# A change to a kernel

A Trainium2 kernel in raw Bass. Each change is traced through the code before it is run; then its result is given, and at the end why.

## The inputs

From the reference program:

~~~python
kernel_name = 'mk_gnn_preln_d4_gnn_r8_c96fd2'
~~~

The reference program's inputs, by name, type and shape:

~~~text
x: float32 [12500, 96]
src: int32 [200000]
dst: int32 [200000]
edge_attr_96: float32 [200000, 96]
L0_gnn_W0: float32 [2, 96, 96]
L0_gnn_b0: float32 [2, 96]
L0_gnn_W1: float32 [2, 96, 96]
L0_gnn_b1: float32 [2, 96]
L0_gnn_W2: float32 [2, 192, 96]
L0_gnn_b2: float32 [2, 96]
L1_gnn_W: float32 [96, 96]
L1_gnn_b: float32 [96]
L2_gnn_W1: float32 [96, 96]
L2_gnn_b1: float32 [96]
L2_gnn_W2: float32 [96, 96]
L2_gnn_b2: float32 [96]
L2_gnn_W3: float32 [96, 96]
L2_gnn_b3: float32 [96]
L3_gnn_Wm1: float32 [192, 96]
L3_gnn_bm1: float32 [96]
L3_gnn_Wm2: float32 [96, 96]
L3_gnn_bm2: float32 [96]
L3_gnn_Wu1: float32 [192, 96]
L3_gnn_bu1: float32 [96]
L3_gnn_Wu2: float32 [96, 96]
L3_gnn_bu2: float32 [96]
~~~

## The kernel

This version passes the check below. Parts that the changes do not touch are left out, as marked.

~~~python
from contextlib import ExitStack
import concourse.bass as bass
from concourse import mybir
F32 = mybir.dt.float32
I32 = mybir.dt.int32
I16 = mybir.dt.int16
F16 = mybir.dt.float16
BF16 = mybir.dt.bfloat16
FP8 = mybir.dt.float8e4
U8 = mybir.dt.uint8
ALU = mybir.AluOpType
ACT = mybir.ActivationFunctionType
AX = mybir.AxisListType.X
N, D = 12500, 96
E = 200000
NT = 98
NPAD = NT * 128
P = 128
TPG = 8
GE = P * TPG
GROUPS = -(-E // GE)
LAST = E - GE
MASKED = (GROUPS * GE - E) // TPG
TAIL = (GROUPS - 1) * GE
TAIL_TILES, TAIL_ROWS = -(-(E - TAIL) // P), (E - TAIL) % P
SHORT = 16 * (TPG - TAIL_TILES)
TAIL_WHOLE = TAIL + (E - TAIL) // P * P
WIN = 128
EXTRA = (N - 1) // WIN
SPLIT = 55
DB = 57
DG = 113
HEAD, SKIP = DB - SPLIT, DG - 108
GG = GROUPS - DG
DT = DG * TPG
TURNS, SLOTS, SIDE = 11, 8, 5
AC = 7
ACW = NT // AC * WIN
LOADS = ((0, 4), (4, 3))
LOADED = [m for m, n in LOADS]
FAR = -1.0e6
EPS = 1e-5
COUNT_MAX = 15.5
WN = 4
WPB = WIN // WN
WINDOWS = DB * WPB
BATCHES = -(-WINDOWS // P)
MW = NT * WN
ROW = 16
T2_ROWS = DT * P // ROW + 1
T2_BODY = T2_ROWS // ROW * ROW - ROW
QUADS = WPB // 4
BUILD_B = (1, 5, 7)
RING = 8
FIRST_BUILD = 14
CLEAR_AT = (0, 6400, 7957, 9514, 11071, N + WIN)
CONSTANTS = 8 + len(CLEAR_AT) - 1
PREPARE_AT = {32 * c - 22: c for c in range(1, BATCHES)}
SETUP_FD = 8
SETUP_ROWS = SETUP_FD + 7
SETUP_T = SETUP_ROWS + 2 + BATCHES + 2
SETUP_EXTRA = SETUP_T + 3 + 18 + 4
SETUP_ROWI = SETUP_EXTRA + 2 + 6
SETUP_TURNED = SETUP_ROWI + 1
SETUP_DONE = SETUP_TURNED + 6 + 3 + 3 + 2 + 4 + 4 + 2 + 7
COUNTED = SETUP_DONE + 4
DEGREES = COUNTED + 5 + 3
PIECES_FIRST, PIECES_TENTHS = 10, 48
def pieces_before(t):
    if t <= SKIP:
        return 0
    return min(DB * AC, PIECES_FIRST + (t - 1 - SKIP) * PIECES_TENTHS // 10)
PLACE = 4
FIRST_QUAD = HEAD * QUADS
FIRST_GROUP_QUAD = FIRST_QUAD + 5 * SKIP
LISTS_AT = {1 + 3 * n: n for n in range(12)}
TURN_BATCH_AT = {32 * c - 21 + (FIRST_GROUP_QUAD - 32 * c + 24) % 5 + 5 * n: (c, n) for c in range(1, BATCHES) for n in range(2)}
LEAD = 5
PW, PQ = 3 * D + 2, 3 * D
TURN_AT = 3
HALVES, UNITS = 2, 2 * TURNS
UNIT_AT = 4
LATE = 3
FOURS = NT // 4
UT = 5
def unit_slots():
    slots, free = {}, 0
    for u in range(TURNS - 1):
        done = (HEAD + SIDE * (u + 1)) * AC + TURN_AT + 1
        first = max(free, next(t for t in range(TURNS * SLOTS) if pieces_before(t + 1) >= done))
        second = max(first + 4, (u + 1) * SLOTS + UNIT_AT)
        slots[0, u], slots[1, u] = first, second
        free = second + 3
    return slots
UNIT_SLOTS = unit_slots()
def units_in(t):
    return [(half, u, t - UNIT_SLOTS[half, u]) for u in range(TURNS - 1) for half in range(HALVES)
            if 0 <= t - UNIT_SLOTS[half, u] < 4]
PHASES = ("in", "l0a", "l0b", "l1", "l2a", "l2b", "l2c")
PRODUCT_AFTER = {"l0b": 1, "l1": 1, "l2a": 1, "l2b": 1, "l2c": 1}
PER = {"uns": (0, 1, 1, 0, 0, 0, 0), "ags": (0, 1, 1, 1, 1, 1, 1), "hts": (0, 1, 1, 0, 0, 0, 0), "out": (0, 1, 1, 1, 1, 1, 1),
       "clr": (0, 1, 1, 0, 0, 0, 1), "xc": (1, 1, 2, 1, 0, 0, 1), "sq": (1, 1, 2, 1, 0, 0, 1),
       "var": (1, 1, 2, 1, 0, 0, 1), "sd": (1, 1, 2, 1, 0, 0, 1), "read": (0, 1, 1, 1, 1, 1, 1),
       "chain": (3, 3, 7, 5, 1, 1, 6), "h": (1,) * 7, "hi": (1,) * 7, "r1": (1,) * 7, "mid": (1,) * 7, "lo": (1,) * 7, "tab": (1,) * 7, "par": (0, 1, 1, 1, 1, 1, 0),
       "tr": (0, 0, 0, 1, 1, 1, 1), "ev": (0, 0, 0, 1, 1, 1, 1), "pq": (0,) * 6 + (1,), "pqc": (0,) * 6 + (1,),
       "xl": (0, 0, 1, 1, 0, 0, 1), "res": (0, 0, 1, 1, 0, 0, 1), "ht": (0,) * 6 + (1,), "q": (0,) * 6 + (1,)}
def build(nc, t, out):
    ctx = ExitStack()
    with ctx:
        def sb(name, shape, dt=F32):
            return ctx.enter_context(nc.sbuf_tensor(name, shape, dt))
        def sem(name):
            return ctx.enter_context(nc.semaphore(name))
        def dram(name, shape):
            return nc.dram_tensor(name, shape, F32, kind="Internal").ap()
        tables = [dram(f"table{k}", (P, NT * D)) for k in range(2)]
        table_rows = [table.rearrange("p (j f) -> (p j) f", f=D) for table in tables]
        qtable = nc.dram_tensor("qtable", (NPAD + WIN, PQ), BF16, kind="Internal").ap()
        degs = dram("degs", (1, NPAD))
        xres = dram("xres", (P, NT * D))
        hturned = dram("hturned", (D, NPAD))
        newparts = [nc.dram_tensor(f"newparts{k}", (P, NT * PQ), BF16, kind="Internal").ap() for k in range(2)]
        part_rows = [parts.rearrange("p (j q) -> (p j) q", q=PQ) for parts in newparts]
        t2 = nc.dram_tensor("t2", (T2_ROWS, 2 * P), I32, kind="Internal").ap()
        dpad = nc.dram_tensor("dpad", (1, 3 * P), I32, kind="Internal").ap()
        amat = nc.dram_tensor("amat", (DB * P * NT * WIN, 1), U8, kind="Internal").ap()
        amat_rows = amat.rearrange("(r n) a -> r (n a)", n=NT * WIN)
        AGG = sb("AGG", [D + 1, N + WIN])
        PARTS = sb("PARTS", [P, NT * PW], BF16)
        SRC = sb("SRC", [P, (GROUPS + 1) * TPG], I32)
        REL = sb("REL", [P, (GROUPS + 1) * TPG])
        GF = sb("GF", [P, PLACE * TPG * (D + 1)])
        G = GF[:, :].rearrange("p (k i f) -> p k i f", k=PLACE, i=TPG)
        GP0 = GF[:, 0:TPG * PW].bitcast(BF16).rearrange("p (k i q) -> p k i q", k=2, i=TPG)
        IDX = sb("IDX", [P, 2, TPG], I32)
        QW = sb("QW", [P, PLACE, PQ], BF16)
        work = sb("work", [P, 11720])
        UW, NW = UT * D, UT * P
        XC = work[:, 5376:5376 + UW]
        SQ = work[:, 5856:5856 + UW]
        H = work[:, 6336:6336 + UW]
        HTS = work[0:D + 1, 6816:6816 + NW]
        NPT = work[:, 7456:7456 + UT * PQ // 2].bitcast(BF16)
        XL = work[:, 8176:8176 + UW]
        FREE3 = sb("FREE3", [P, 2944])
        AGS = [FREE3[0:D + 1, 2304:2304 + NW], work[0:D + 1, TPG * WIN:TPG * WIN + NW]]
        GW = TPG * PQ // 2
        GP = [place.bitcast(BF16).rearrange("p (i q) -> p i q", i=TPG) for place in (
            GF[:, 0:GW], GF[:, GW:2 * GW], work[:, 8656:8656 + GW], work[:, 8656 + GW:8656 + 2 * GW])]
        XIN = [work[:, k * UW:(k + 1) * UW] for k in range(4)]
        RIN = work[:, 2048:2048 + UW]
# ... lines 152 to 206 left out
        CM = sb("CM", [P, DB])
# ... lines 208 to 269 left out
        e_pre = sem("e_pre")
# ... lines 271 to 274 left out
        e_rows = [sem(f"e_rows{k}") for k in range(PLACE)]
        f_oh, f_sum, f_acc = (sem(n) for n in ("f_oh", "f_sum", "f_acc"))
# ... lines 277 to 279 left out
        f_rows = [sem(f"f_rows{k}") for k in range(PLACE)]
# ... lines 281 to 325 left out
        def place_of(g):
            return (g + SKIP) % PLACE
        def landed(g, passes=0):
            every = -(-(GG - g % PLACE) // PLACE)
            return (passes * every + g // PLACE + 1) * 16 * TPG
# ... lines 331 to 371 left out
        def _(sp):
# ... lines 373 to 441 left out
            def new_parts(a):
                with sp.If(fast > 0):
                    for k in range(2):
                        sp.wait_ge(a_st[k], 16 * ((DB + 1 - k) // 2))
                    sp.wait_ge(S["par"], prev16(S, "par", a, UNITS - 3))
                    for m in range(AC):
                        sp.wait_ge(d_mm, a * DB * AC + m + 1)
                        if m not in (3, 6):
                            load_parts(a, (m,))
                        for first, n in LOADS:
                            if m == first + n - 1:
                                load_pieces(0, a * DB, first, n)
# ... lines 454 to 471 left out
            for b in range(DB):
# ... lines 473 to 478 left out
            with sp.If(fast > 0):
                sp.wait_ge(f_acc, 2 + GG)
                sp.wait_ge(d_add, 1 + DB)
# ... lines 482 to 489 left out
            for a in range(1, 6):
                if a > 1:
                    new_parts(a)
                with sp.If(fast > 0):
                    with sp.Fori(1, DB) as d:
                        load_block(d, a * DB)
# ... lines 496 to 500 left out
            def table_window(g, k, reused=True):
                if reused:
                    sp.wait_ge(e_pre, g * 2 - 6)
# ... lines 504 to 553 left out
                    if units:
                        out_rows(o - 1)
                        turned_rows(o)
                for g in range(GROUPS - 8, GROUPS):
                    if g + 2 < GROUPS:
                        destinations(g + 2, min((g + 2) * GE, LAST), g % 4)
                        table_window(g + 2, (g + 2) % 4)
                    edge_loads(g, min(g * GE, LAST), g % 4)
                if units:
                    out_rows(FOURS - 2)
                    turned_rows(FOURS - 1)
            for name in ("tab", "q", "ht", "res"):
                sp.wait_ge(S[name], 16 * done(S, name, 6))
            sp.sem_inc(z_st, 16)
            with sp.If(fast > 0):
                edge_network(True)
            with sp.Else():
                edge_network(False)
                with sp.If(n_extra > 0):
                    sp.wait_ge(e_acc, 2 + GROUPS)
                    with sp.Fori(0, EXTRA) as j:
                        sp.wait_ge(x_acc, j + (6 * EXTRA + 1))
                        base = load(sp, ET.SP, XI[0:1, bass.ds(j + P, 1)], N - 1)
                        row = load(sp, ET.SP, XI[0:1, bass.ds(j + 2 * P, 1)], LAST)
                        sp.dma_start(ATTR[0], attributes(row)).then_inc(x_ld, 16)
                        sp.dma_start(QW[:, 0, :], qtable[bass.ds(base, WIN), :]).then_inc(x_ld, 16)
                turned_rows(0)
                with sp.Fori(0, FOURS - 1) as f:
                    out_rows(f)
                    turned_rows(f + 1)
            out_rows(FOURS - 1)
            turned_rows(FOURS)
            out_rows(FOURS)
            sp.dma_start(out[N - N % P:N, :], HF[0:N % P, D:2 * D]).then_inc(z_st, 16)
            sp.wait_ge(z_st, 16 * (FOURS + 3))
        @block.gpsimd
        def _(pool):
            pool.memset(QW[:, :, :], 0.0).then_inc(s_const, 1)
            pool.memset(ones[:, :], 1.0).then_inc(s_const, 1)
            pool.iota(IOI[:, 0:MW], pattern=[[1, MW]], base=0, channel_multiplier=0).then_inc(s_const, 1)
            pool.iota(IOI[:, MW:MW + 1], pattern=[[1, 1]], base=0, channel_multiplier=1).then_inc(s_const, 1)
            pool.memset(ident[:, :], 0.0).then_inc(s_const, 1)
            pool.memset(epsc[:, :], EPS).then_inc(s_const, 1)
            pool.memset(zcol[:, :], 0.0).then_inc(s_const, 1)
            pool.wait_ge(s_const, 7)
            pool.affine_select(out=ident[:, :], in_=ident[:, :], compare_op=ALU.not_equal, fill=1.0,
                               base=0, pattern=[[-1, P]], channel_multiplier=1).then_inc(s_const, 1)
            tile_rows = t["dst"][0:DT * P].rearrange("(r k) -> r k", k=P)
            pool.wait_ge(s_dv, SETUP_T)
            for c in range(BATCHES):
                pool.indirect_dma_start(DR[:, c, :].bitcast(I32), None, tile_rows,
                                        bass.IndirectOffsetOnAxis(ap=TI[:, c:c + 1], axis=0)).then_inc(s_rb, 16)
            def window_rows(c):
                if c:
                    pool.wait_ge(b_tr, 2 * c)
                pool.indirect_dma_start(RB[:, :], None, t2,
                                        bass.IndirectOffsetOnAxis(ap=ROWI[:, c:c + 1], axis=0)).then_inc(s_rb, 16)
            pool.wait_ge(s_dv, SETUP_ROWI)
            pool.wait_ge(s_t2, 64)
            window_rows(0)
            pool.wait_ge(s_ready, 1)
            n_extra = load(pool, ET.Pool, NX[0:1, 0:1], EXTRA)
            def gather(a, k, i, landed):
                pool.indirect_dma_start(G[:, k, i, 0:D], None, table_rows[a % 2],
                                        bass.IndirectOffsetOnAxis(ap=IDX[:, k, i:i + 1], axis=0)).then_inc(landed, 16)
            def group(a, k, when, idx, landed):
                pool.wait_ge(idx, when)
                pool.nop(nofuse=True)
                for i in range(TPG):
                    gather(a, k, i, landed)
            def extras(a):
                with pool.If(n_extra > 0):
                    with pool.Fori(0, EXTRA) as j:
                        group(a, 0, j + (a * EXTRA + 1), x_idx, x_rows[a // 4])
            def first_tile(g, i):
                tile = (DG + g) * TPG + i
                pool.indirect_dma_start(GP0[:, g % 2, i, 0:PQ], None, part_rows[0],
                                        bass.IndirectOffsetOnAxis(ap=SRC[:, tile:tile + 1], axis=0)
                                        ).then_inc(f_rows[place_of(g)], 16)
            def gather_tile(a, k, tile, i, landed):
                pool.indirect_dma_start(G[:, k, i, 0:D], None, table_rows[a % 2],
                                        bass.IndirectOffsetOnAxis(ap=SRC[:, tile:tile + 1], axis=0)).then_inc(landed, 16)
            def rows_of(a, g, i):
                if i == 0 and (a or g > 1):
                    pool.wait_ge(f_sum, a * GG + g - 1 if a else g + 1)
                if a == 0:
                    first_tile(g, i)
                else:
                    tile = (DG + g) * TPG + i
                    pool.indirect_dma_start(GP[place_of(g)][:, i, :], None, part_rows[a % 2],
                                            bass.IndirectOffsetOnAxis(ap=SRC[:, tile:tile + 1], axis=0)
                                            ).then_inc(f_rows[place_of(g)], 16)
            def tiles_of(g, groups):
                return TPG if g < groups - 1 else TAIL_TILES
            def first_aggregation():
                window_rows(1)
                pool.wait_ge(s_parts, 16 * UNITS)
                pool.wait_ge(s_src, 7)
                c = 2
                for g in range(GG):
                    while c < BATCHES and 5 * g + FIRST_GROUP_QUAD + 21 >= 32 * c:
                        window_rows(c)
                        c += 1
                    for i in range(tiles_of(g, GG)):
                        rows_of(0, g, i)
            def all_groups(a):
                with pool.Fori(0, GROUPS // 2) as i:
                    for k in range(2):
                        group(a, k, i * 2 + (a * GROUPS + k + 1), a_idx, a_rows[a // 4][k])
                extras(a)
            def aggregation(a):
                if a == 1:
                    with pool.If(fast == 0):
                        pool.wait_ge(R["tab"], 16 * done(R, "tab", 1))
                with pool.If(fast > 0):
                    if a == 1:
                        for k in range(2):
                            pool.wait_ge(a_st[k], 16 * ((DB + 1 - k) // 2))
                    pool.wait_ge(S["par"], 16 * done(S, "par", a))
                    pool.nop(nofuse=True)
                    for g in range(GG):
                        for i in range(tiles_of(g, GG)):
                            rows_of(a, g, i)
                with pool.Else():
                    pool.wait_ge(S["tab"], 16 * done(S, "tab", a))
                    pool.nop(nofuse=True)
                    all_groups(a)
            def edge_network():
                pool.wait_ge(S["tab"], 16 * done(S, "tab", 6))
                pool.nop(nofuse=True)
                for g in range(GROUPS):
                    if g >= PLACE:
                        pool.wait_ge(e_pre, 2 * (g - PLACE + 1))
                    for n in range(tiles_of(g, GROUPS)):
                        gather_tile(6, g % PLACE, g * TPG + n, n, e_rows[g % PLACE])
                extras(6)
            first_aggregation()
            pool.wait_ge(s_fast, 1)
            fast = load(pool, ET.Pool, FAST[0:1, 0:1], 1)
            with pool.If(fast == 0):
                pool.wait_ge(f_sum, 2 + GG)
                pool.memset(G[:, :, :, D:D + 1], 1.0).then_inc(s_const, 1)
                pool.wait_ge(s_const, CONSTANTS + 1)
                pool.wait_ge(S["tab"], 16 * done(S, "tab", 0))
                pool.nop(nofuse=True)
                all_groups(0)
            for a in range(1, 6):
                aggregation(a)
            edge_network()
        @block.scalar
        def _(act):
            def load_in(v):
                t0, n, _ = tiles(v % 2, v // 2)
                if v >= 4:
                    act.wait_ge(S["xc"], this(S, "xc", 0, v - 4))
                whole_tiles = min(n, N // P - t0)
                act.dma_start(u3(XIN[v % 4], whole_tiles), rows_dram(t["x"], t0, whole_tiles)).then_inc(n_in[v % 4], 16)
                if whole_tiles < n:
                    act.dma_start(XIN[v % 4][0:N % P, whole_tiles * D:(whole_tiles + 1) * D],
                                 t["x"][N - N % P:N, :]).then_inc(n_xt, 16)
            for v in range(4):
                load_in(v)
            for name in ("ags", "hts", "clr", "sq", "sd", "hi", "mid"):
                act.sem_inc(S[name], 1)
                act.sem_inc(R[name], 1)
            for name in ("tab", "par"):
                act.sem_inc(S[name], 16)
                act.sem_inc(R[name], 16)
            for name in ("xl", "res", "ht", "q"):
                act.sem_inc(S[name], 16)
            act.sem_inc(S["ev"], 1)
            act.wait_ge(s_const, 8)
            def clear_sums(n):
                c0, c1 = CLEAR_AT[n], CLEAR_AT[n + 1]
                act.activation(AGG[:, c0:c1], zcol[0:D + 1, 0:1].to_broadcast([D + 1, c1 - c0]), ACT.Copy
                               ).then_inc(s_const, 1)
            clear_sums(0)
            def copy_turned_parts(s, phase, half, u):
                t0, n, v = tiles(half, u)
                hts, at_banks = buffers(phase, half, u)[3], banks(phase, half, u)
                act.wait_ge(s["uns"], this(s, "uns", phase, v))
                act.wait_ge(s["out"], before(s, "out", phase, half, u))
                act.nop(nofuse=True)
                last = act.activation(hts[0:D, 0:min(n, 4) * P], PS[0:D, at_banks[1], 0:min(n, 4) * P], ACT.Copy)
                if n > 4:
                    last = act.activation(hts[0:D, 4 * P:n * P], turned_at(at_banks, 4), ACT.Copy)
                last.then_inc(s["hts"], 1)
            def stage(s, phase, half, u):
                t0, n, v = tiles(half, u)
                act.wait_ge(s["out"], before(s, "out", phase, half, u))
                act.nop(nofuse=True)
                act.activation(buffers(phase, half, u)[7][:, 0:n * P], AGG[:, bass.ds(t0 * P, n * P)], ACT.Copy
                               ).then_inc(s["ags"], 1)
            def clear(s, phase, half, u):
                t0, n, v = tiles(half, u)
                if PHASES[phase] in ("l0a", "l0b", "l2c"):
                    act.wait_ge(s["ags"], this(s, "ags", phase, v))
                    act.nop(nofuse=True)
                    act.activation(AGG[0:D, bass.ds(t0 * P, n * P)], zcol[0:D, 0:1].to_broadcast([D, n * P]),
                                   ACT.Copy).then_inc(s["clr"], 1)
            def square(s, phase, half, u, part=0):
                _, n, v = tiles(half, u)
                xc, sq = buffers(phase, half, u)[0:2]
                act.wait_ge(s["xc"], stat(s, "xc", phase, half, u, part))
                act.activation(sq[:, 0:n * D], xc[:, 0:n * D], ACT.Square).then_inc(s["sq"], 1)
            def root(s, phase, half, u, part=0):
                _, n, v = tiles(half, u)
                cols = buffers(phase, half, u)[8]
                unbiased = part == 0 and PHASES[phase] in ("l0a", "l0b")
                act.wait_ge(s["var"], stat(s, "var", phase, half, u, part))
                act.activation(cols[2][:, 0:n], cols[1][:, 0:n], ACT.Sqrt, bias=0.0 if unbiased else epsc[:, 0:1],
                               scale=1.0 / (D - 1) if unbiased else 1.0 / D).then_inc(s["sd"], 1)
            def store_rows(s, phase, half, u):
                t0, n, v = tiles(half, u)
                h, xl = (buffers(phase, half, u)[k] for k in (2, 5))
                if PHASES[phase] == "l2c":
# ... lines 770 to 941 left out
            def place_quad(q):
                b = q // QUADS
                if b >= DB:
# ... lines 945 to 958 left out
            def first_pass():
                at_r = {0: (0, stage_clear), 1: (0, copy_turned_parts), 4: (0, square), 6: (0, root),
                        8: (0, rows_and_first), 10: (0, second_part), 12: (0, store_parts)}
                for q in range(DB * QUADS):
# ... lines 963 to 973 left out
                act.wait_ge(d_add, 1 + DB)
                act.wait_ge(f_acc, 2 + GG)
# ... lines 976 to 989 left out
            def beside(a):
                if a == 1:
                    degrees()
                for t in range(TURNS * SLOTS):
                    for half, u, q in units_in(t):
                        if q == 0 and half == 0:
                            act.wait_ge(d_add, a * DB + HEAD + SIDE * (u + 1) + 1)
                        if q == 0 and half == 1:
                            act.wait_ge(f_acc, a * GG + SLOTS * (u + 1) + UNIT_AT - SKIP + 2)
                        step(S, a + 1, q, half, u)
                act.wait_ge(d_add, 1 + (a + 1) * DB)
                act.wait_ge(f_acc, 2 + (a + 1) * GG)
# ... lines 1002 to 1023 left out
            def edge_network(units):
                def group(g, k):
                    act.wait_ge(e_out, g * 2 + 2)
                    if isinstance(g, int) and g == GROUPS - 1:
                        relu(g * 2, k % 2, e_pre, e_rel, 1, TAIL_TILES * P)
                        return
                    relu(g * 2, k % 2, e_pre, e_rel)
# ... lines 1031 to 1070 left out
            with act.If(fast == 0):
                act.wait_ge(f_sum, 2 + GG)
# ... lines 1073 to 1080 left out
            for a in range(1, 6):
                if a == 1:
                    for k in range(2):
                        act.wait_ge(a_st[k], 16 * ((DB + 1 - k) // 2))
# ... lines 1085 to 1108 left out
        def _(dve):
# ... lines 1110 to 1125 left out
            def consts():
# ... lines 1127 to 1133 left out
                link(dve.tensor_scalar(WL[0:HEAD * WPB, 0:1], WL[0:HEAD * WPB, 0:1], float(DB * WIN), None, ALU.add))
# ... lines 1135 to 1210 left out
            def guards():
                link(dve.tensor_scalar(top, BASE_F[:, DG:DG + 1], float(DB * WIN), None, ALU.is_lt))
# ... lines 1213 to 1215 left out
                link(dve.tensor_scalar(clear_of, BASE_F[:, DG:DG + 1], float((SPLIT - UT) * WIN), None, ALU.is_ge))
# ... lines 1217 to 1223 left out
                g1 = DG + SLOTS + UNIT_AT - SKIP
# ... lines 1225 to 1494 left out
            def make_quad(q):
                if q >= DB * QUADS:
# ... lines 1497 to 1554 left out
            def beside(a):
                g0, b0 = a * GG, a * DB
# ... lines 1557 to 1568 left out
                def window(t):
                    g = t - SKIP
                    dve.wait_ge(f_sum, g + (g0 + 3))
                    dve.tensor_reduce(WSB[t % 2], PS[:, t % 2, 0:3 * D].rearrange("p (m f) -> p f m", m=3), AX,
                                      ALU.add).then_inc(f_cp, 1)
                    if g + 2 < GG:
                        make(g + 2, t % 2, g + (g0 + 3), f_sum, f_oh, first=DG, tiles_of=OHB)
                def add_window(g, k, blocks):
                    base = load(dve, ET.DVE, BASE_I[0:1, bass.ds(g + DG, 1)], N - 1)
                    dve.wait_ge(f_turn, g + (g0 - GG + 1))
# ... lines 1579 to 1598 left out
                for k in range(2):
                    make(k, (k + SKIP) % 2, g0 + 2, f_sum, f_oh, first=DG, tiles_of=OHB)
# ... lines 1601 to 1605 left out
                add_block(DB - 1, GG - 1)
                add_window(GG - 1, (SLOTS - 1) % 2, DB)
                last_units(S, a + 1)
            def first_pass():
# ... lines 1610 to 1625 left out
                def sum_group(g):
                    dve.wait_ge(f_sum, g + 3)
                    dve.tensor_reduce(WSUM[:, 0:D], PS[:, 0, 0:3 * D].rearrange("p (m f) -> p f m", m=3), AX, ALU.add)
                    dve.tensor_copy(WSUM[:, D:D + 1], PS[:, 0, 3 * D:3 * D + 1]).then_inc(g_cp, 1)
                def add_group(g):
                    add(g, 0, g - 2, g_turn, f_acc, rows, first=DG, dense=added["blocks"] + 1, accumulated=g + 2)
                    added["groups"] += 1
                def make_group(g):
                    if g < GG:
                        make(g, g % 2, g + 1, f_sum, f_oh, first=DG, places=IOF[:, 0:WIN], tiles_of=OHB)
# ... lines 1636 to 1660 left out
                for q in range(DB * QUADS):
# ... lines 1662 to 1685 left out
                sum_parts(DB - 1)
                sum_group(GG - 1)
                add_group(GG - 1)
# ... lines 1689 to 1691 left out
                add_block(DB - 1)
                link(dve.tensor_copy(PLACES, IOF[:, 0:WIN]))
                last_units(S, 1)
            def can_be_fast():
                dve.wait_ge(b_chk, 2 * DB)
# ... lines 1697 to 1737 left out
            def edge_network(units):
                def turned(g, k, pair):
                    dve.wait_ge(e_dst[k], pair * 16 + 16)
                    if not isinstance(g, int) or g > 1:
                        dve.wait_ge(e_pre, g * 2 - 2)
# ... lines 1743 to 1800 left out
            with dve.If(fast == 0):
                dve.wait_ge(f_sum, 2 + GG)
# ... lines 1803 to 1826 left out
        def _(pe):
# ... lines 1828 to 1833 left out
            for s, v in ((a_sum, 2), (e_sum, 2), (f_sum, 2), (e_out, 2), (d_mm, AC)):
# ... lines 1835 to 1989 left out
            def with_dense(a):
                g0, b0 = a * GG, a * DB
                piece_tiles = NT // AC
                def gathered(t):
                    g = t - SKIP
                    pe.wait_ge(f_oh, g0 + g + 1)
                    short = 0 if t % PLACE != PLACE - 1 else SHORT * (a + (g == GG - 1))
                    pe.wait_ge(f_rows[t % PLACE], landed(g, a) - short)
                    pe.wait_ge(f_acc, g0 + g + 1)
                    tiles_in = TAIL_TILES if g == GG - 1 else TPG
                    for n in range(tiles_in):
                        last = pe.matmul(PS[:, t % 2, 0:PQ], OHB[t % 2][:, n, :], GP[t % PLACE][:, n, :],
                                         start=(n == 0), stop=(n == tiles_in - 1))
                    last.then_inc(f_sum, 1)
                def turn_window(t):
                    pe.wait_ge(f_cp, g0 - GG + t - SKIP + 1)
                    pe.transpose(PS[0:D, t % 2, 3 * P:4 * P], WSB[t % 2], ident[:, :]).then_inc(f_turn, 1)
                def piece(d, m):
                    if m in LOADED:
                        pe.wait_ge(d_ld[m], d * 16 + (b0 - DB + 1) * 16)
# ... lines 2010 to 2057 left out
                turn_sums(DB - 1)
                turn_window(TURNS * SLOTS - 1)
                pe.wait_ge(d_add, 1 + b0 + DB)
                last_units(S, a + 1)
            def first_pass():
# ... lines 2063 to 2078 left out
                def gathered(g):
                    pe.wait_ge(f_oh, g + 1)
                    pe.wait_ge(f_rows[place_of(g)], landed(g) - (SHORT if g == GG - 1 else 0))
                    pe.wait_ge(f_acc, g + 2)
                    pe.wait_ge(b_bt, turned["batches"])
                    n = TPG if g < GG - 1 else TAIL_TILES
# ... lines 2085 to 2087 left out
                    last.then_inc(f_sum, 1)
# ... lines 2089 to 2117 left out
                for d in range(DB):
# ... lines 2119 to 2122 left out
                    for j in range(NT):
                        while w < WPB and w * 14 // 5 <= j:
                            if d + 1 < DB:
# ... lines 2126 to 2133 left out
                turn_group(GG - 1)
                pe.wait_ge(s_dv, COUNTED)
                pe.transpose(PS[0:1, 7, 0:P], col[:, 5:6], ident[:, :]).then_inc(s_pe, 1)
                turn_sums(DB - 1)
                pe.wait_ge(d_add, 1 + DB)
                pe.wait_ge(s_ones, 1)
                last_units(S, 1)
            def edge_network(units):
                def hidden_layer(g, k, quad):
# ... lines 2143 to 2146 left out
                    first_layer(k % 2, k % 4, e_pre, tiles_of(g))
# ... lines 2148 to 2249 left out
~~~

## The check

Each version is built for the chip and then run in the instruction-level simulator with its race detector on. The run must end, and the outputs must be finite and agree with the reference within bounds. A version can fail by a data race, a semaphore race, a deadlock, NaN or inf, wrong values, a read of memory that it has not written, or a refusal by the build. The simulator fills memory that was never written with NaN and refuses most reads of bytes that still belong to an earlier tile.

## Change 1, to the kernel above

~~~diff
--- before.py
+++ after.py
@@ -28,8 +28,8 @@
 WIN = 128
 EXTRA = (N - 1) // WIN
 SPLIT = 55
-DB = 57
-DG = 113
+DB = 59
+DG = 117
 HEAD, SKIP = DB - SPLIT, DG - 108
 GG = GROUPS - DG
 DT = DG * TPG
@@ -65,7 +65,7 @@
 SETUP_DONE = SETUP_TURNED + 6 + 3 + 3 + 2 + 4 + 4 + 2 + 7
 COUNTED = SETUP_DONE + 4
 DEGREES = COUNTED + 5 + 3
-PIECES_FIRST, PIECES_TENTHS = 10, 48
+PIECES_FIRST, PIECES_TENTHS = 10, 52
 def pieces_before(t):
     if t <= SKIP:
         return 0
~~~

### Trace

1. Diff inventory.
   - `DB` 57→59: dense block count. It sizes `CM`, `amat` and `WINDOWS`, and enters the `d_*`, `a_st` and `b_chk` counts.
   - `DG` 113→117: first gathered group. It moves `GG`, `DT`, `T2_ROWS`, the `SRC` indices, and `f_rows`, `f_sum` and `f_acc`.
   - `PIECES_TENTHS` 48→52: pace of the dense pieces. It feeds `pieces_before` and through it `UNIT_SLOTS`.

2. Derived values, old to new. HEAD 2→4, SKIP 5→9, GG 83→79, DT 904→936. DB = HEAD + 5·11 = 59 and GG + SKIP = 88 = TURNS·SLOTS, so both identities still hold. WINDOWS 1824→1888, and BATCHES stays 15.

3. Do ring places or parities slip? SKIP mod 4 stays 1, so `place_of` is unchanged. The last group is g=78, t=87, place 3, which is the place the `SHORT` term names. `landed(78,0)` = (19+1)·128 = 2560, less 16·5 = 80, gives 2480: 19 full groups of 128 and three tiles of 16 give 2432+48 = 2480. A middle group g=40 waits for 11·128 on place 1 and is the eleventh there. DB and GG stay odd. These counts close.

4. Space and operand bounds. `CM` grows by 8 bytes per partition. `WL[0:HEAD*WPB, 0:1]` becomes 0:128, exactly the partition limit. T2_ROWS = 7489 = 468·16+1, the same remainder as 7233 = 452·16+1. The last batch has 96 windows, within 128. Nothing here is illegal.

5. First-pass placement. FIRST_GROUP_QUAD = 32+45 = 77. Group 78 falls at 77+390 = 467, inside 59·8 = 472 quads. On the Pool queue, g=0 gives 98, so `window_rows(2)` and `window_rows(3)` both go before group 0. The latter waits for `b_tr` 6, batches 0 to 2. Batch 2's turn slots are 43+2 = 45 and 50, before quad 77. No cycle shows there. The body of the turning code is left out.

6. Does the fast path still run? Uniform sorted destinations would put group 117 near 117·1024/16 = 7488, against `DB*WIN` = 7552 in `top`. Its lower guard is 50·128 = 6400. `g1` = 117+12−9 = 120, as before. The old case was about 7232 against 7296, so the margin is the same 64 nodes. The fast path is therefore expected.

7. Do the pieces all fit in 88 turns? `pieces_before(88)` = min(413, 10 + 78·52//10) = min(413, 415) = 413. At 87 it is 410. All dense pieces are issued.

8. Unit slots by hand. The condition is `pieces_before(t + 1) >= (HEAD + 5(u+1))*7 + 4`.
   - u=0: 67. (t−9)·5.2 must reach 57, so t=20. second = max(24, 12) = 24, free 27.
   - u=4: 207. 197/5.2 gives 38, so t=47. second = max(51, 44) = 51, free 54.
   - u=8: 347. 337/5.2 gives 65, so t=74. second = 78, free 81.
   - u=9: 382. 71·5.2 gives 369, short of 372; 72 gives 374, so t=81. second = max(85, 84) = 85.

9. Is slot 85 late enough to matter? `units_in` yields q = t − slot for 0..3, so the second half of unit 9 needs t = 85, 86, 87, 88. The printed loop is `for t in range(TURNS * SLOTS)`, ending at 87. Step q=3 of (half 1, u=9) is never produced. In the old code done = 368, 75·4.8 = 360 gives t=80 and second = 84, so q=3 sat exactly on t=87. The old schedule had no slack.

10. Could another printed line issue q=3? `units_in` covers u in `range(TURNS - 1)`, which is 0..9, and `beside` on ScalarE calls `step(S, a + 1, q, half, u)` only from that loop. `last_units` follows; its body is left out, but unit u=10 is the only one `units_in` excludes. The body of `step` is also left out, so exactly which instructions q=3 holds is not printed.

11. Consequence. A unit's chain carries stage semaphores: `PER` counts one increment per unit for `uns`, `ags`, `out`, `par` and others. Waits such as `act.wait_ge(s["out"], before(...))` and Pool's `pool.wait_ge(S["par"], 16 * done(S, "par", a))` count every unit. If the fourth quarter carries tail increments or the operations that lead to the store, those totals stay short during phase a+1=2 and the waiters never advance. If it held only data work, stale parts would give wrong values instead.

12. Weighing. Buffer places, counts, bounds and piece totals close. The lost quarter step is deterministic on the fast path in every `beside` pass. Since its stages are tied together by counted waits, a hang during the first side pass ranks first, with wrong values second.

Verdict before the run: it deadlocks (chance of passing: 9 in 100).

### Result

The version deadlocked.

~~~text
DeadlockException: Deadlock detected!
simulate(): machine quiescent with 45 timeline(s) still parked — deadlock:
  core 0 I-25134: parked on SemWait { wait: SyncWait { sync_type: semaphore, id: 110, ant_name: Some("n_uns"), wait_mode: sem_ge_imm, wait_value: Some(44), wait_reg: None }, receive_overhead_ns: 4 }
  core 0 I-38489: parked on SemWait { wait: SyncWait { sync_type: semaphore, id: 113, ant_name: Some("n_out"), wait_mode: sem_ge_imm, wait_value: Some(44), wait_reg: None }, receive_overhead_ns: 7 }
  core 0 I-385: parked on SemWait { wait: SyncWait { sync_type: semaphore, id: 110, ant_name: Some("n_uns"), wait_mode: sem_ge_imm, wait_value: Some(45), wait_reg: None }, receive_overhead_ns: 0 }
  core 0 I-6072: parked on SemWait { wait: SyncWait { sync_type: semaphore, id: 127, ant_name: Some("n_par"), wait_mode: sem_ge_imm, wait_value: Some(720), wait_reg: None }, receive_overhead_ns: 8 }
[cut]
~~~

## Trying a fix

Step 9 names the fault but omits `free`: `first` is 20 + 7u, so unit 9 starts at 83 and 87, losing q = 1, 2, 3. Waits on `n_uns` 44/45, `n_out` 44 and `n_par` 720 = 16·(1 + 44) fit one missing second-phase unit. The message is cut.

~~~diff
--- before.py
+++ after.py
@@ -89,5 +89,5 @@
         done = (HEAD + SIDE * (u + 1)) * AC + TURN_AT + 1
         first = max(free, next(t for t in range(TURNS * SLOTS) if pieces_before(t + 1) >= done))
-        second = max(first + 4, (u + 1) * SLOTS + UNIT_AT)
+        second = max(first + 3, (u + 1) * SLOTS + UNIT_AT)
         slots[0, u], slots[1, u] = first, second
         free = second + 3
~~~

Units may now follow every six turns. First slots become 20, 27, 34, 41, 47, 54, 61, 68, 74, 81; unit 9's second half takes 84 to 87. `units_in` lists half 0's q=3 before half 1's q=0, so step order stays, and `free = second + 3` already permits the mirrored overlap. The risk is a left-out buffer or bank guard that relied on the spare turn, or a hidden later fault; a pass is likelier. Chance of passing: 77 in 100.

The patched version passed the check.

The run confirms that fitting unit 9 inside the loop cures the fault with `DB`, `DG` and the pace kept; it was not run on a chip. A unit's halves may now share a turn, so that separation is given up. The code that picks a unit's buffers and banks is left out, so only the passing run shows that they bear this overlap. The forecast's "spare turn" is false: q=3 fell on `first + 3` and the other half began at `first + 4`, with no turn between. Unit 9 still has no slack.

## Why change 1 failed

The rule comes from the code: a counted wait needs every increment that it counts, and `units_in` emits only turns that the loop visits. Before the change, 35 pieces at 4.8 a turn took about 7.3 turns, so the seven-turn floor set by `free` never delayed a unit. The program itself lacks the instructions, so a chip would hang too; the Trainium skill's "Debugging Trainium Hangs" names unsatisfiable semaphore waits as such a cause.

The trace in hindsight. The forecast of a deadlock was right. Steps 8 and 9 decided it: the second half of u=9 runs past a loop that ends at 87. Their slot values are partly false, because step 8 drops the carried `free`: u=3 leaves it at 48, so u=4 takes 48 and 52 instead of 47 and 51, u=8 takes 76 and 80, and u=9 takes 83 and 87 instead of 81 and 85. Step 9 therefore names too little as lost, and steps 11 and 12 repeat this when they speak of one lost quarter. The old slots 80 and 84 are right. Step 11 left two outcomes open, a hang or wrong values, because the body of `step` is left out; the run settles it as a hang. Step 10 relied on the unprinted `last_units` covering only u=10, and the result agrees. Step 6's view that the fast path runs is supported, since `beside` must run for this omission to matter. The patched version keeps the new constants and passes, so the check finds no second fault in them.

To carry over. When constants that feed a computed slot table change, compute the last unit's final quarter slot, carrying `free` through every unit, and compare it with the last trip of the loop that emits it; an entry past the end is dropped silently and later counted waits starve.
